# A change to a kernel

A Trainium2 kernel in raw Bass. Each change is traced through the code before it is run; then its result is given, and at the end why.

## The inputs

The reference program's inputs, by name, type and shape:

~~~text
L0_attn_x: float32 [2, 4096, 256]
L0_attn_weight_qkv: float32 [256, 768]
L0_attn_out_w: float32 [256, 256]
L0_attn_out_b: float32 [256]
L0_ffn_w1: float32 [1024, 256]
L0_ffn_b1: float32 [1024]
L0_ffn_w2: float32 [256, 1024]
L0_ffn_b2: float32 [256]
L1_attn_ln_gamma: float32 [256]
L1_attn_ln_beta: float32 [256]
L1_attn_W_up: float32 [256, 256]
L1_attn_b_up: float32 [256]
L1_attn_conv_w: float32 [128, 1, 3]
L1_attn_conv_b: float32 [128]
L1_attn_W_delta: float32 [128, 128]
L1_attn_b_delta: float32 [128]
L1_attn_W_B: float32 [128, 64]
L1_attn_W_C: float32 [128, 64]
L1_attn_A_log: float32 [128, 64]
L1_attn_D: float32 [128]
L1_attn_W_down: float32 [128, 256]
L1_attn_b_down: float32 [256]
L1_ffn_gate_w: float32 [16, 256]
L1_ffn_Wg: float32 [16, 512, 256]
L1_ffn_Wu: float32 [16, 512, 256]
L1_ffn_Wd: float32 [16, 256, 512]
L1_ffn_Ws_g: float32 [512, 256]
L1_ffn_Ws_u: float32 [512, 256]
L1_ffn_Ws_d: float32 [256, 512]
~~~

## The kernel

This version passes the check below. Parts that the changes do not touch are left out, as marked.

~~~python
from contextlib import ExitStack
import concourse.bass as bass
from concourse import mybir
F32 = mybir.dt.float32
F32R = mybir.dt.float32r
F16 = mybir.dt.float16
I32 = mybir.dt.int32
U32 = mybir.dt.uint32
ALU = mybir.AluOpType
ACT = mybir.ActivationFunctionType
AX_X = mybir.AxisListType.X
P = 128
BATCH = 2
SEQ = 4096
TOKENS = BATCH * SEQ
D = 256
DC = D // P
GROUP = 512
GT = GROUP // P
GROUPS = SEQ // GROUP
BANK = 512
# ... lines 22 to 25 left out
        self.engine, self.passed, self.base = engine, {}, {}
    def wait_ge(self, sem, value):
        if value > self.passed.get(sem.name, 0):
            self.engine.wait_ge(sem, self.base.get(sem.name, 0) + value)
            self.passed[sem.name] = value
    def count_on(self, sem, base):
        self.base[sem.name], self.passed[sem.name] = base, 0
class Stage:
    def __init__(self, nc, ctx, sems, name):
        self.nc, self.ctx, self.sems, self.name = nc, ctx, sems, name
    def sb(self, name, shape, dtype=F32):
        return self.ctx.enter_context(self.nc.sbuf_tensor(f"{name}_sb", shape, dtype))
    def ring(self, name, n, shape, dtype=F32):
        return [self.sb(f"{name}{i}", shape, dtype) for i in range(n)]
    def ps(self, name, shape):
        return self.ctx.enter_context(self.nc.psum_tensor(name, shape, F32))
    def sem(self, name):
        return self.sems.enter_context(self.nc.semaphore(f"{self.name}_{name}"))
    def sem_ring(self, name, n):
        return [self.sem(f"{name}{i}") for i in range(n)]
# ... lines 46 to 54 left out
    for _ in main:
# ... lines 56 to 69 left out
    for _ in main:
# ... lines 71 to 73 left out
def no_steps(n):
    for _ in range(n):
        yield
class Constants(Stage):
    def __init__(self, nc, ctx, sems):
        super().__init__(nc, ctx, sems, "consts")
# ... lines 80 to 91 left out
class Fence:
    def __init__(self, nc, sems):
        self.sem = sems.enter_context(nc.semaphore("stage_end"))
    def compute(self, e, w, stage):
        e.drain().then_inc(self.sem, 1)
        w.wait_ge(self.sem, 5 * stage)
    def queue(self, e, w, stage, landings):
        for sem, value in landings:
            w.wait_ge(sem, value)
        e.drain().then_inc(self.sem, 1)
        w.wait_ge(self.sem, 5 * stage)
class LayerNorm(Stage):
    def __init__(self, nc, ctx, sems, name):
        super().__init__(nc, ctx, sems, name)
        self.stats = self.sb(f"{name}_stats", [P, GT, 6])
        self.moments = self.sb(f"{name}_moments", [P, GT, 2])
        self.rstd = self.sb(f"{name}_rstd", [P, 2, GT])
        self.s_stats = self.sem("stats")
        self.s_moments = self.sem("moments")
# ... lines 111 to 113 left out
def norm_statistics_vector(e, w, k, src, call):
    n = len(src)
    w.wait_ge(k.s_normed, call * n)
    for j in range(n):
        e.bn_stats(k.stats[:, j, :], src[j]).then_inc(k.s_stats, 1)
        w.wait_ge(k.s_stats, call * n + j + 1)
        e.bn_aggr(k.moments[:, j, :], k.stats[:, j, :]).then_inc(k.s_moments, 1)
def norm_rstd_gpsimd(e, w, k, consts, n, call):
    w.wait_ge(k.s_moments, (call + 1) * n)
    e.tensor_scalar(k.rstd[:, 0, 0:n], k.moments[:, 0:n, 1], LN_EPS, None, ALU.add).then_inc(k.s_eps, 1)
# ... lines 124 to 126 left out
def norm_shift_gpsimd(e, w, k, n, call):
    e.tensor_scalar(k.shift[:, 0, 0:n], k.moments[:, 0:n, 0], -1.0, None, ALU.mult).then_inc(k.s_shift, 1)
# ... lines 129 to 131 left out
def norm_apply_vector(e, w, k, src, dst, call):
    w.wait_ge(k.s_rstd, call + 1)
    for j in range(len(src)):
        e.tensor_scalar(dst[j], src[j], k.moments[:, j, 0:1], k.rstd[:, 1, j:j + 1],
                        ALU.subtract, ALU.mult).then_inc(k.s_normed, 1)
class KeysValues(Stage):
    def __init__(self, nc, ctx, sems):
        super().__init__(nc, ctx, sems, "kv")
# ... lines 140 to 143 left out
HID_BANKS = 3
X_BUFFERS = 3
# ... lines 146 to 156 stand in the diff
BIAS_AT = FFN_LAG + 3
GATES_AT = FFN_LAG + 5
KEEPS = 5
class Layer0Weights(Stage):
    def __init__(self, nc, ctx, sems, a):
        super().__init__(nc, ctx, sems, "w0")
# ... lines 163 to 182 left out
    def raw_room(self, room, ffn):
        self.raw_w1T = room.sb("w1T_raw", [P, DC, self.hidden])
        self.raw_w2T = room.sb("w2T_raw", [P, self.hb, D])
        self.raw_qkv = room.sb("qkv_raw", [P, 3 * DC, D])
        self.raw_wo = room.sb("wo_raw", [P, DC, D])
        self.low = room.sb("low_band", [P, 3 * DC, P], F16)
        self.raw_w1 = ffn.g_out[0:2]
        flat = ffn.g_out[2][:, :, :].rearrange("p a b -> p (a b)")
        self.wk = flat[:, 0:DC * D].rearrange("p (c n) -> p c n", c=DC)
        self.wq_low = flat[:, 2 * D:3 * D].rearrange("p (c n) -> p c n", c=DC)
# ... lines 193 to 202 stand in the diff
SUM2_AT = 5
ALPHA2_AT = 6
VO_AT = 7
VO_OUT_AT = 8
def weights0_sync(e, w, k, a, n):
    if n == QKV_AT:
        e.dma_start(k.raw_qkv[:, :, :], a["qkvT"].rearrange("(c p) n -> p c n", p=P)).then_inc(k.s_qkv, 16)
        e.dma_start(k.raw_w1T[:, :, :], a["w1T"].rearrange("(c p) h -> p c h", p=P)).then_inc(k.s_w1T, 16)
        for half in range(2):
            rows = slice(half * GT * P, (half + 1) * GT * P)
            e.dma_start(k.raw_w1[half][:, :, :], a["w1"][rows, :].rearrange("(f p) d -> p f d", p=P)).then_inc(k.s_w1, 16)
# ... lines 214 to 233 left out
        for half in range(2):
# ... lines 235 to 282 left out
class Ffn0(Stage):
    def __init__(self, nc, ctx, sems):
# ... lines 285 to 295 left out
        self.ln = LayerNorm(nc, ctx, sems, "ln0")
        self.s_x = self.sem_ring("x_landed", X_BUFFERS)
        self.s_g_saved = self.sem_ring("g_saved", G_BUFFERS)
        self.s_turned = self.sem("turned")
# ... lines 300 to 313 left out
def ffn0_order(b, hidden, out, load, after, begin):
    first = b * GROUPS
# ... lines 316 to 327 left out
def ffn0_sync(e, w, k, wt, a, b, g_dram):
    x_dram = a["x"]
    def load(G, s):
        if s == 0:
            w.wait_ge(k.s_turned, 2 * (G - X_BUFFERS + 1))
            w.wait_ge(k.s_kv, KEEPS * (G - X_BUFFERS + 1))
            e.dma_start(k.x[G % X_BUFFERS][:, :, :], x_dram[G * GROUP:(G + 1) * GROUP, :].rearrange("(j p) d -> p j d", p=P)).then_inc(k.s_x[G % X_BUFFERS], 16)
# ... lines 335 to 342 left out
    ffn0_order(b, nothing, nothing, load, after, lambda n: weights0_sync(e, w, wt, a, n))
def ffn0_landings(k, b):
    n = (b + 1) * GROUPS
# ... lines 346 to 358 stand in the diff
        for j in (2 * half, 2 * half + 1):
# ... lines 360 to 368 stand in the diff
            w.wait_ge(k.s_xt_16, G + 1)
            w.wait_ge(k.s_xt_hi, 2 * G + 1)
            w.wait_ge(k.s_hid, 8 * (G - 1))
            e.tensor_tensor(k.xt_lo[G % 2][:, :], k.turn_bank[:, :], f32(k.xt_hi[G % 2][:, :]), ALU.subtract).then_inc(k.s_xt_lo, 1)
        if s == TURN1_AT + 2:
            cols = slice(G % GROUPS * GROUP, (G % GROUPS + 1) * GROUP)
            w.wait_ge(k.s_xt_hi, 2 * G + 2)
            e.tensor_tensor(kv.k_lo[:, cols], k.turn_bank[:, :], f32(kv.k_hi[:, cols]), ALU.subtract).then_inc(k.s_xt_lo, 1)
# ... lines 377 to 396 left out
def ffn0_gpsimd(e, w, k, wt, kv, consts, b):
    def keep(G):
# ... lines 399 to 401 left out
        w.wait_ge(k.ln.s_normed, GT * (G + 1))
# ... lines 403 to 409 left out
    def load(G, s):
        if s == LN_RSTD_AT:
            norm_rstd_gpsimd(e, w, k.ln, consts, GT, G)
        if s == KEEP_AT:
            keep(G)
        if s == TURN0_AT + 2:
            cols = slice(G % GROUPS * GROUP, (G % GROUPS + 1) * GROUP)
            w.wait_ge(k.s_xt_16, G + 1)
            e.tensor_scalar(kv.k16[:, cols], k.xt_16[G % 2][:, :], 1.0, 0.0, ALU.mult, ALU.add).then_inc(k.s_kv, 1)
# ... lines 419 to 425 left out
def ffn0_tensor(e, w, k, wt, kv, consts, b):
    def load(G, s):
        if s not in (TURN0_AT, TURN1_AT):
            return
        c, x = (TURN0_AT, TURN1_AT).index(s), k.x[G % X_BUFFERS]
        w.wait_ge(k.ln.s_normed, GT * (G + 1))
        w.wait_ge(k.s_xt_lo, 2 * G + c)
        w.wait_ge(consts.ready, CONSTS_READY)
        for j in range(GT):
            turned = e.transpose(k.turn_bank[:, j * P:(j + 1) * P], x[:, j, c * P:(c + 1) * P], consts.identity[:, :])
        turned.then_inc(k.s_turned, 1)
    def hidden(H):
        G, f = divmod(H, 8)
# ... lines 439 to 445 left out
        for n, part in enumerate(parts):
# ... lines 447 to 449 left out
        G, block = divmod(H, 8)
# ... lines 451 to 466 left out
def ffn0_scalar(e, w, k, wt, kv, b):
    def load(G, s):
        if s == TURN0_AT + 1:
            w.wait_ge(k.s_turned, 2 * G + 1)
            w.wait_ge(k.s_kv, KEEPS * (G - 1))
            e.activation(k.xt_16[G % 2][:, :], k.turn_bank[:, :], ACT.Copy).then_inc(k.s_xt_16, 1)
            w.wait_ge(k.s_hid, 8 * (G - 1))
            e.activation(k.xt_hi[G % 2][:, :], k.turn_bank[:, :], ACT.Copy).then_inc(k.s_xt_hi, 1)
        if s == TURN1_AT + 1:
            g = G % GROUPS
            w.wait_ge(k.s_turned, 2 * G + 2)
            e.activation(kv.k_hi[:, g * GROUP:(g + 1) * GROUP], k.turn_bank[:, :], ACT.Copy).then_inc(k.s_xt_hi, 1)
# ... lines 479 to 505 left out
STEPS = TILES * KEY_CHUNKS
# ... lines 507 to 511 left out
        self.y_bank = self.ps("ybank", [P, BANK])
# ... lines 513 to 524 left out
        self.xn = self.sb("xn_out_b", [P, D])
        self.ln = LayerNorm(nc, ctx, sems, "ln1")
# ... lines 527 to 534 left out
        self.s_turned = self.sem("turned")
# ... lines 536 to 552 left out
        self.s_xn = self.sem("xn_saved")
# ... lines 554 to 561 left out
WEIGHTS = 3 * (EXPERTS + 1)
# ... lines 563 to 567 left out
def attention_order(b, scores, running_max, exponentials, turn, values, accumulate, queries, residual):
    first, last = b * STEPS, (b + 1) * STEPS - 1
# ... lines 570 to 716 left out
        for half in range(2 if t < WEIGHTS else 0):
# ... lines 718 to 728 left out
def attention_tensor(e, w, k, wt, kv, consts, b):
    def scores(i, half):
        t, c = divmod(i, KEY_CHUNKS)
        G = t // GT
# ... lines 733 to 755 left out
    def turn(i, half):
# ... lines 757 to 759 left out
        for j in range(4):
            kb = 4 * half + j
            turned = e.transpose(k.pt[n % 2][:, j * P:(j + 1) * P], k.p[i % 2][:, kb * P:(kb + 1) * P], consts.identity[:, :])
# ... lines 763 to 776 left out
    def residual(t):
# ... lines 778 to 782 left out
        for c in range(DC):
            turned = e.transpose(k.misc[:, c * P:(c + 1) * P], acc[:, c * P:(c + 1) * P], consts.identity[:, :])
# ... lines 785 to 823 left out
CHUNK = 512
CHUNKS = SEQ // CHUNK
ALL_CHUNKS = BATCH * CHUNKS
INNER = 128
STATES = 64
# ... lines 829 to 834 left out
class ScanWeights(Stage):
    def __init__(self, nc, ctx, sems):
        super().__init__(nc, ctx, sems, "w1")
# ... lines 838 to 854 left out
        self.a = self.sb("a_neg", [P, STATES])
        self.select = self.sb("select_state", [P, STATES], F32R)
        self.vectors = self.sem("vectors")
        self.landed = self.sem("landed")
        self.s_a = self.sem("a")
        self.s_hi = self.sem("hi")
# ... lines 861 to 866 stand in the diff
            self.raw_delta = room.sb("wdelta_raw", [P, INNER])
            self.raw_bc = room.sb("bc_raw", [P, 2, 2, STATES])
            self.raw_down = room.sb("down_raw", [P, D])
            self.raw_select = room.sb("select_raw", [P, STATES])
def scan_weights_sync(e, w, k, a):
    col = lambda ap: ap.rearrange("(c p) -> p c", p=P)
    for dst, src in ((k.gamma, col(a["ln_gamma"])), (k.beta, col(a["ln_beta"])), (k.b_up, col(a["b_up"])),
                     (k.conv_w, a["conv_w"]), (k.conv_b, col(a["conv_b"])), (k.b_delta, col(a["b_delta"])),
                     (k.skip, col(a["D"])), (k.a, a["A_log"]), (k.b_down, a["b_down"].rearrange("(o d) -> o d", o=1))):
        e.dma_start(dst[:, :], src, allow_slow_non_contiguous=True).then_inc(k.vectors, 16)
    e.dma_start(k.raw_up[:, :, :], a["W_up"].rearrange("(c p) n -> p c n", p=P)).then_inc(k.landed, 16)
    e.dma_start(k.raw_delta[:, :], a["W_delta"]).then_inc(k.landed, 16)
    for m, name in enumerate(("W_B", "W_C")):
        for twice in range(2):
            e.dma_start(k.raw_bc[:, m, twice, :], a[name]).then_inc(k.landed, 16)
    e.dma_start(k.raw_down[:, :], a["W_down"]).then_inc(k.landed, 16)
def scan_weights_landings(k):
    return [(k.vectors, 16 * 9), (k.landed, 16 * 7)]
def scan_weights_scalar(e, w, k):
    w.wait_ge(k.vectors, 16 * 9)
    e.activation(k.a[:, :], k.a[:, :], ACT.Exp).then_inc(k.s_a, 1)
def scan_weights_gpsimd(e, w, k):
    e.memset(k.raw_select[:, :], 0.0).then_inc(k.s_select, 1)
    for half in range(2):
        w.wait_ge(k.s_select, half + 1)
        e.affine_select(out=k.raw_select[:, :], in_=k.raw_select[:, :], compare_op=ALU.not_equal, fill=1.0,
                        base=-STATES * half, pattern=[[-1, STATES]], channel_multiplier=1).then_inc(k.s_select, 1)
def scan_weights_tensor(e, w, k, bank):
    w.wait_ge(k.vectors, 16 * 9)
    w.wait_ge(k.landed, 16 * 7)
    for half in range(2):
        for c in range(DC):
            last = e.matmul(bank[:, half:half + 1], k.raw_up[:, c, half * INNER:(half + 1) * INNER], k.beta[:, c:c + 1],
                            start=(c == 0), stop=(c == DC - 1))
    last.then_inc(k.s_shift, 1)
def scan_weights_vector(e, w, k, bank, consts):
    w.wait_ge(k.s_a, 1)
    e.tensor_scalar(k.a[:, :], k.a[:, :], -1.0, None, ALU.mult)
    w.wait_ge(k.landed, 16 * 7)
    w.wait_ge(k.vectors, 16 * 9)
    w.wait_ge(consts.ready, CONSTS_READY)
    for tap in range(3):
        e.tensor_scalar(k.taps[:, tap, :], consts.identity[:, :], k.conv_w[:, tap:tap + 1], None, ALU.mult)
    w.wait_ge(k.s_shift, 1)
    e.tensor_tensor(k.b_up[:, :], bank[:, 0:DC], k.b_up[:, :], ALU.add)
    for c in range(DC):
        e.tensor_scalar(k.raw_up[:, c, :], k.raw_up[:, c, :], k.gamma[:, c:c + 1], None, ALU.mult).then_inc(k.s_scaled, 1)
    w.wait_ge(k.s_scaled, DC)
    raw = (k.raw_up[:, :, :], k.raw_delta[:, :], k.raw_bc[:, :, :, :].rearrange("p m t n -> p m (t n)"), k.raw_down[:, :])
    hi = (k.up_hi[:, :, :], k.delta_hi[:, :], k.bc_hi[:, :, :], k.down_hi[:, :])
    lo = (k.up_lo[:, :, :], k.delta_lo[:, :], k.bc_lo[:, :, :], k.down_lo[:, :])
    for n in range(4):
        e.tensor_copy(hi[n], raw[n]).then_inc(k.s_hi, 1)
# ... lines 920 to 926 stand in the diff
        self.banks = [self.ps(f"layer1_bank{i}", [P, BANK]) for i in range(n)]
# ... lines 928 to 941 left out
    def wait_filled(self, w, *key):
        w.wait_ge(self.filled(*key), self.order[key] // len(self.banks) + 1)
    def wait_emptied(self, w, *key):
# ... lines 945 to 950 stand in the diff
CONV_AT = 19
DELTA_AT = 24
DU_AT = 33
B_AT = 33
C_AT = 35
PREPARE_STEPS = 38
PAIRS_AT = (5, 7)
DOWN_STEPS = 10
def part(table, step):
    return table.index(step) if step in table else None
# ... lines 961 to 966 left out
class Scan(Stage):
    def __init__(self, nc, ctx, sems, y_bank, decay_banks, c_bank):
        super().__init__(nc, ctx, sems, "scan")
        self.y_bank, self.decay_banks, self.c_bank = y_bank, decay_banks, c_bank
        pair = [P, PAIR, CHUNK]
        one = [P, CHUNK]
        self.xn = self.sb("scan_xn", [P, GT, D])
# ... lines 974 to 983 left out
        self.b_out = self.sb("scan_b_out", [STATES, CHUNK])
# ... lines 985 to 991 left out
        self.ln = LayerNorm(nc, ctx, sems, "ln_scan")
        self.ln.shift = self.sb("ln_scan_shift", [P, 2, GT])
        self.ln.s_shift = self.sem("ln_shift")
        self.s_xn = self.sem("xn_landed")
# ... lines 996 to 1008 left out
        self.s_b_saved = self.sem("b_saved")
# ... lines 1010 to 1037 left out
def scan_order(prepare, load_residual, load_b, broadcast_c, drive, recur, decay, read_out, add_up, keep, down):
    yield from prepare(0)
    helpers = Helpers()
    for i in range(-B_AHEAD, ITEMS + LAG + 1):
# ... lines 1042 to 1071 left out
            if m == PAIRS - 1:
                helpers.down.insert(0, down(c))
# ... lines 1074 to 1085 stand in the diff
    def rows(dram, c, pair):
        first = c * CHUNK + pair * 2 * P
        return dram[first:first + 2 * P, :].rearrange("(j p) d -> p j d", p=P)
    def load_residual(c):
        for pair in range(GT // 2):
            w.wait_ge(k.s_out[pair], 32 * c)
            e.dma_start(k.out[pair][:, :, :], rows(xn_dram, c, pair)).then_inc(k.s_out[pair], 16)
    def load_b(i):
        c, m = divmod(i, PAIRS)
        w.wait_ge(k.s_b_saved, 16 * (c + 1))
        w.wait_ge(k.s_drive, i - B_BUFFERS + 1)
        e.dma_start(k.b_wide[i % B_BUFFERS][:, :, :], b_dram[c][m * PAIR:(m + 1) * PAIR, :].partition_broadcast(P)).then_inc(k.s_b[i % B_BUFFERS], 16)
    def down(c):
        for s in range(DOWN_STEPS):
            pair = part(PAIRS_AT, s - 2)
            if pair is not None:
                fills.wait_emptied(w, "down", c, pair)
                e.dma_start(rows(s_dram, c, pair), k.out[pair][:, :, :]).then_inc(k.s_out[pair], 16)
            yield
    yield from scan_order(prepare, load_residual, load_b, nothing, nothing, nothing, nothing, nothing, nothing, nothing, down)
# ... lines 1106 to 1112 stand in the diff
        for j in range(2 * half, 2 * half + 2):
            e.bn_stats(k.ln.stats[:, j, :], k.xn[:, j, :]).then_inc(k.ln.s_stats, 1)
            w.wait_ge(k.ln.s_stats, GT * c + j + 1)
            e.bn_aggr(k.ln.moments[:, j, :], k.ln.stats[:, j, :]).then_inc(k.ln.s_moments, 1)
    def turned_lower(c, ci):
# ... lines 1118 to 1120 left out
        e.tensor_tensor(k.yt_lo[:, ci, :], fills.bank("turned", c, ci), f32(k.yt_hi[:, ci, :]),
                        ALU.subtract).then_inc(fills.emptied("turned", c, ci), 1)
# ... lines 1123 to 1126 left out
    def delta(c):
        X, C = k.temp[3][:, :], k.temp[2][:, :]
        w.wait_ge(k.s_soft, SOFT * (c + 1))
        w.wait_ge(k.s_decay, STATES * (c - 1))
# ... lines 1131 to 1133 left out
    def c_lower(c):
        s = k.cc[c % 2]
        w.wait_ge(k.s_bc_hi, c + 1)
        e.tensor_tensor(s[STATES:P, :], fills.bank("bc", c, 1)[STATES:P, :], f32(s[STATES:P, :]),
# ... lines 1138 to 1143 stand in the diff
            if ci is not None:
                turned_lower(c, ci)
            if s == LEFT_AT and c % CHUNKS == 0:
                head(c)
            if s == DELTA_AT + 7:
                delta(c)
            if s == C_AT + 1:
                c_lower(c)
            yield
    def recur(S):
        i, j = divmod(S, PAIR)
        c, n = divmod(S, STATES)
        w.wait_ge(k.s_decay, S + 1)
        w.wait_ge(k.s_drive, i + 1)
# ... lines 1158 to 1167 left out
    def skip(c):
        w.wait_ge(k.s_y, STATES * (c + 1))
        w.wait_ge(k.s_delta, min(c + 2, ALL_CHUNKS))
        w.wait_ge(k.s_g_lo, c)
        e.scalar_tensor_tensor(k.temp[3][:, :], k.u[c % 2][:, :], wt.skip[:, 0:1], k.y_bank[:, :], ALU.mult, ALU.add).then_inc(k.s_skip, 1)
# ... lines 1173 to 1186 left out
def scan_gpsimd(e, w, k, fills, wt, consts):
# ... lines 1188 to 1206 left out
    def delta_u(c):
        w.wait_ge(k.s_delta, c + 1)
        fills.wait_emptied(w, "conv", c)
        w.wait_ge(k.s_drive, PAIRS * (c - 1))
# ... lines 1211 to 1216 stand in the diff
            if s == CONV_AT + 3:
                u_lower(c)
            if s == DELTA_AT + 2:
                one_and_z(c)
            if s == DELTA_AT + 4:
                lost(c)
            if s == DELTA_AT + 6:
                found(c)
            if s == DU_AT:
                delta_u(c)
            yield
    def drive(i):
        c = i // PAIRS
        w.wait_ge(k.s_b[i % B_BUFFERS], 16 * (i // B_BUFFERS + 1))
        w.wait_ge(k.s_du, c + 1)
        w.wait_ge(k.s_scan, PAIR * (i - DRIVE_BUFFERS + 1))
        e.tensor_tensor(k.drive[i % DRIVE_BUFFERS][:, :, :], k.b_wide[i % B_BUFFERS][:, :, :],
                        k.du[c % 2][:, :].unsqueeze(1).broadcast_to([P, PAIR, CHUNK]), ALU.mult).then_inc(k.s_drive, 1)
# ... lines 1235 to 1248 left out
    yield from scan_order(prepare, nothing, nothing, nothing, drive, nothing, nothing, nothing, nothing, nothing, down)
def scan_tensor(e, w, k, fills, wt, consts):
    def turned(c, ci):
        w.wait_ge(k.ln.s_normed, GT * (c + 1))
        bank = fills.take(w, "turned", c, ci)
        for j in range(GT):
            last = e.transpose(bank[:, j * P:(j + 1) * P], k.xn[:, j, ci * P:(ci + 1) * P], consts.identity[:, :])
        last.then_inc(fills.filled("turned", c, ci), 1)
# ... lines 1257 to 1262 stand in the diff
            e.matmul(bank, wt.up_hi[:, ci, cols], k.yt_lo[:, ci, :], start=False, stop=False)
            last = e.matmul(bank, wt.up_lo[:, ci, cols], k.yt_hi[:, ci, :], start=False, stop=(ci == DC - 1))
        last.then_inc(fills.filled(what, c), 1)
    def conv(c):
        fills.wait_emptied(w, "left", c)
        bank = fills.take(w, "conv", c)
        for tap in range(3):
            last = e.matmul(bank, wt.taps[:, tap, :], k.left[:, tap:tap + CHUNK], start=(tap == 0), stop=(tap == 2))
# ... lines 1271 to 1277 left out
    def b_and_c(c, m):
        cols = slice(0, STATES if m == 0 else P)
# ... lines 1280 to 1285 stand in the diff
            if s == LEFT_AT:
                up(c, "left", slice(0, INNER))
            if s == RIGHT_AT:
                up(c, "gate", slice(INNER, 2 * INNER))
            if s == CONV_AT:
                conv(c)
            if s == DELTA_AT:
                from_u(c, wt.delta_hi[:, :], wt.delta_lo[:, :], "delta", c)
            if s == B_AT:
                b_and_c(c, 0)
            if s == C_AT:
                b_and_c(c, 1)
            yield
    def broadcast_c(i):
        c, m = divmod(i, PAIRS)
        fills.wait_emptied(w, "bc", c, 1)
        w.wait_ge(k.s_ch, i)
        for j in range(PAIR):
            n = m * PAIR + j
            last = e.matmul(k.c_bank[:, j, :], wt.select[:, n:n + 1].broadcast_to([P, P]), k.cc[c % 2][:, :], start=True, stop=True)
        last.then_inc(k.s_c, 1)
    def add_up(S):
        i, j = divmod(S, PAIR)
        c, n = divmod(S, STATES)
# ... lines 1310 to 1312 left out
        e.matmul(k.y_bank[:, :], consts.identity[:, :], k.ch[i % CH_BUFFERS][:, j, :], start=(n == 0), stop=(n == STATES - 1)).then_inc(k.s_y, 1)
# ... lines 1314 to 1332 left out
def scan_scalar(e, w, k, fills, wt):
    A, B, C, X = (t[:, :] for t in k.temp)
    def apply(c, half):
        w.wait_ge(k.ln.s_shift, 2 * c + 2)
        w.wait_ge(k.s_xn, 16 * (c + 1))
        for j in range(2 * half, 2 * half + 2):
            e.activation(k.xn[:, j, :], k.xn[:, j, :], ACT.Identity, bias=k.ln.shift[:, 1, j:j + 1],
                         scale=k.ln.rstd[:, 1, j:j + 1]).then_inc(k.ln.s_normed, 1)
    def turned_upper(c, ci):
        fills.wait_filled(w, "turned", c, ci)
        if c > 0:
            fills.wait_filled(w, "gate", c - 1)
        e.activation(k.yt_hi[:, ci, :], fills.bank("turned", c, ci), ACT.Copy).then_inc(k.s_yt_hi, 1)
    def left(c):
# ... lines 1347 to 1350 left out
            fills.wait_emptied(w, "left", c - 1)
# ... lines 1352 to 1357 stand in the diff
    def right(c):
# ... lines 1359 to 1368 left out
    def u_upper(c):
        fills.wait_emptied(w, "conv", c)
        if c > 0:
            fills.wait_filled(w, "bc", c - 1, 1)
# ... lines 1373 to 1391 left out
    def b_out(c):
        fills.wait_filled(w, "bc", c, 0)
        w.wait_ge(k.s_b_saved, 16 * c)
        e.activation(k.b_out[:, :], fills.bank("bc", c, 0)[0:STATES, :], ACT.Copy).then_inc(fills.emptied("bc", c, 0), 1)
    def c_upper(c):
        fills.wait_filled(w, "bc", c, 1)
        w.wait_ge(k.s_c, PAIRS * (c - 1))
# ... lines 1399 to 1404 stand in the diff
            if ci is not None:
# ... lines 1406 to 1420 left out
            if s == B_AT + 1:
                b_out(c)
            if s == C_AT + 1:
                c_upper(c)
            yield
    def decay(S):
        c, n = divmod(S, STATES)
        w.wait_ge(k.s_delta, c + 1)
        w.wait_ge(k.s_scan, S - DECAY_BANKS + 1)
        e.activation(k.decay_banks[S % DECAY_BANKS][:, :], k.delta[c % 2][:, :], ACT.Exp, scale=wt.a[:, n:n + 1]).then_inc(k.s_decay, 1)
    def keep(i):
        m = i % PAIRS
        w.wait_ge(k.s_scan, PAIR * (i + 1))
        e.activation(k.state[:, m * PAIR:(m + 1) * PAIR], k.h[i % H_BUFFERS][:, :, CHUNK - 1], ACT.Copy).then_inc(k.s_kept, 1)
    def gated_upper(c):
        w.wait_ge(k.s_gated, c + 1)
        fills.wait_filled(w, "bc", min(c + 1, ALL_CHUNKS - 1), 1)
# ... lines 1438 to 1445 left out
    yield from scan_order(prepare, nothing, nothing, nothing, nothing, nothing, decay, nothing, nothing, keep, down)
CAPACITY = 2 * SEQ // EXPERTS
LISTS = BATCH * EXPERTS
SLOT_TILES = CAPACITY // P
HIDDEN = 512
HB = HIDDEN // P
# ... lines 1452 to 1459 stand in the diff
PICK_BITS = 3
# ... lines 1461 to 1463 left out
LOGITS_AT = 13
# ... lines 1465 to 1478 left out
        self.rate = SHARED_RATE
class Experts(Stage):
    def __init__(self, nc, ctx, sems):
        super().__init__(nc, ctx, sems, "moe")
# ... lines 1483 to 1491 left out
        with ExitStack() as tmp:
            room = Stage(nc, tmp, sems, "chosen")
            self.scores = room.sb("moe_scores", [P, LISTS, SEQ // P])
            with ExitStack() as inner:
                self.shared_room(Stage(nc, inner, sems, "shared"))
            with ExitStack() as inner:
                self.choose_room(Stage(nc, inner, sems, "choose"))
        with ExitStack() as tmp:
            room = Stage(nc, tmp, sems, "experts")
# ... lines 1501 to 1508 left out
        self.s_gate_raw = self.sem("gate_raw_landed")
# ... lines 1510 to 1517 left out
        self.s_made = self.sem("made")
# ... lines 1519 to 1523 left out
        self.gate_raw = room.sb("gate_raw", [P, DC, EXPERTS])
# ... lines 1525 to 1536 left out
        self.above, self.equal, self.rank, self.tmp = (room.sb(name, full) for name in ("above", "equal", "rank", "tmp"))
# ... lines 1538 to 1546 left out
def moe_order(pace, prepare, shared, choose, experts):
    yield from prepare
    yield from pipeline(range(ALL_GROUPS), shared)
    pace.rate = CHOOSE_RATE
    yield from choose
    pace.rate = MOE_RATE
    yield from pipeline(range(ALL_GROUPS, BLOCKS), experts)
def prepare_steps():
    yield from no_steps(3)
CHOOSE_STEPS = SCORE_BITS + 1 + 4 + 1 + 4 + 1 + 1 + 2 * (LISTS + 1) + 1
def moe_sync(e, w, k, fills, a, pace, xn_dram, acc_dram, list_dram, w_dram):
    def load(q):
        if q >= 2:
# ... lines 1560 to 1577 stand in the diff
            keep(q, pair)
    def choose():
        yield from no_steps(CHOOSE_STEPS - 1)
        wait_lists(w, fills)
        for kind in range(2):
            e.dma_start(list_dram[kind].rearrange("l (a c) -> a l c", a=ROWS16),
                        k.reset[kind * ROWS16:(kind + 1) * ROWS16, :, :]).then_inc(k.s_lists, 16)
        w.wait_ge(k.s_lists, 32)
        slots = lambda kind: list_dram[kind].rearrange("l (p j) -> p l j", p=P)
        as_lists = lambda ap: ap.rearrange("p (l j) -> p l j", j=SLOT_TILES)
        e.dma_start(as_lists(k.tmp[:, 0:SLOT_TILES, :].rearrange("p a b -> p (a b)")), slots(0)).then_inc(k.s_back, 16)
        e.dma_start(as_lists(k.weight[:, :]), slots(1)).then_inc(k.s_back, 16)
        yield
    def fetch(r):
# ... lines 1592 to 1596 left out
        for half, slot in enumerate((k.w_hi[r % 4], k.w_lo[r % 4])):
            e.dma_start(f32(slot[:, :]), w_dram[half][r]).then_inc(k.s_w[r % 4], 16)
    def routed(q, s):
# ... lines 1600 to 1604 left out
def moe_landings(k):
    each = 16 * ALL_GROUPS
    return [(k.s_x[0], each // 2), (k.s_x[1], each // 2), (k.s_saved[0], each), (k.s_saved[1], each),
            (k.s_gather[0], 64 * LISTS // 2), (k.s_gather[1], 64 * LISTS // 2), (k.s_scatter[0], 32 * LISTS),
            (k.s_scatter[1], 32 * LISTS), (k.s_gate_raw, 16), (k.s_lists, 32), (k.s_back, 32)] + [
        (sem, 32) for sem in k.s_ws] + [(sem, 32 * 3 * EXPERTS // 4) for sem in k.s_w]
# ... lines 1611 to 1632 left out
def moe_scalar(e, w, k, fills, pace):
# ... lines 1634 to 1671 left out
    def choose():
        yield from no_steps(CHOOSE_STEPS - 1 - 2 * LISTS)
        for l in range(LISTS):
            yield
            yield
            fills.wait_filled(w, "list", l)
            e.activation(k.reset[0:2 * ROWS16, l, :], fills.bank("list", l)[0:2 * ROWS16, 0:COLS32], ACT.Copy).then_inc(fills.emptied("list", l), 1)
        yield
# ... lines 1680 to 1699 left out
    def shared(q, s):
        block(q, s)
        j = part(DOWN_AT, s - 1)
        if s == LOGITS_AT + 2:
            exponentials(q)
        if s == LOGITS_AT + 4:
            scores(q)
        if j is not None:
            keep(q, j)
    def routed(q, s):
        block(q, s)
        j = part(DOWN_AT, s - 1)
        if j is not None:
# ... lines 1713 to 1720 stand in the diff
        e.tensor_tensor(k.gate_lo[:, :, :], k.gate_raw[:, :, :], f32(k.gate_hi[:, :, :]), ALU.subtract).then_inc(k.s_gate_w, 1)
    def lower(q, f):
# ... lines 1723 to 1726 left out
    def choose():
        wait_down(w, fills, ALL_GROUPS - 1)
        w.wait_ge(k.s_scores, ALL_GROUPS)
        e.affine_select(out=k.below[:, :], in_=consts.ones[:, :], compare_op=ALU.is_gt, fill=0.0,
                        base=0, pattern=[[1, P]], channel_multiplier=-1).then_inc(k.s_made, 1)
        e.memset(k.reset[:, :, :], 1.0).then_inc(k.s_made, 1)
        w.wait_ge(k.s_made, 2)
        e.memset(k.reset[:, :, 0:1], 0.0).then_inc(k.s_made, 1)
        e.iota(k.row_i[:, :], [[P, BATCH * TILES]], base=0, channel_multiplier=1).then_inc(k.s_made, 1)
        e.iota(k.iota_i[:, :], [[1, COLS32]], base=0, channel_multiplier=0).then_inc(k.s_made, 1)
# ... lines 1737 to 1753 left out
    def gather(x, j):
# ... lines 1755 to 1760 left out
        e.indirect_dma_start(k.x[x % 2][:, j, :], None, xn_dram,
                             indirect((b * EXPERTS + expert) * SLOT_TILES + j)).then_inc(k.s_gather[x % 2], 16)
    def scatter(q, j):
# ... lines 1764 to 1768 left out
            w.wait_ge(k.s_scatter[p], 32 * (x - 1))
# ... lines 1770 to 1775 stand in the diff
    def routed(q, s):
        h, j = part(UP_AT, s - 3), part(DOWN_AT, s - 2)
        if s < SLOT_TILES:
            gather(q - ALL_GROUPS, s)
        if h is not None:
# ... lines 1781 to 1787 stand in the diff
        if q > 1:
# ... lines 1789 to 1803 left out
    def choose():
# ... lines 1805 to 1808 left out
        w.wait_ge(k.s_made, 5)
# ... lines 1810 to 1813 left out
        for r in range(SCORE_BITS):
# ... lines 1815 to 1818 left out
            e.tensor_tensor(all_of(k.tmp), all_of(k.scores), over_lists(k.trial[:, :].bitcast(F32)), ALU.is_ge).then_inc(k.s_pick, 1)
            w.wait_ge(k.s_pick, at + 2)
            e.tensor_reduce(k.count[:, :], all_of(k.tmp), AX_X, ALU.add).then_inc(k.s_pick, 1)
# ... lines 1822 to 1848 left out
                e.tensor_tensor(rank, rank, before, ALU.add).then_inc(fills.emptied("before", what, half), 1)
# ... lines 1850 to 1870 left out
        as_int, part = k.tmp[:, :, :].bitcast(I32), k.above[:, :, :].bitcast(I32)
# ... lines 1872 to 1904 left out
    def shared(q, s):
# ... lines 1906 to 1911 left out
def moe_tensor(e, w, k, fills, consts, pace):
    def turn(q, c):
# ... lines 1914 to 1919 left out
        for j in range(GT):
            turned = e.transpose(bank[:, j * P:(j + 1) * P], k.x[q % 2][:, j, c * P:(c + 1) * P], consts.identity[:, :])
# ... lines 1922 to 1977 left out
    def shared(q, s):
# ... lines 1979 to 1985 left out
    def choose():
# ... lines 1987 to 2020 left out
class Combine(Stage):
    def __init__(self, nc, ctx, sems, attn):
# ... lines 2023 to 2033 left out
        sems = [sem for sem, _ in used]
        self.s_x, self.s_s, self.s_m = sems[0:5], sems[5:9], sems[9:13]
        self.s_silu, self.s_mult, self.s_add = sems[13:16]
def combine_bases(w, k):
    for sem, base in k.bases:
# ... lines 2039 to 2041 left out
def combine_sync(e, w, k, x1_dram, s_dram, moe_dram, out_dram):
    combine_bases(w, k)
    def load(g):
        w.wait_ge(k.s_silu, g - 3)
        e.dma_start(k.m[g % 4][:, :, :], final_rows(moe_dram, g)).then_inc(k.s_m[g % 4], 16)
        w.wait_ge(k.s_mult, g - 3)
        e.dma_start(k.s[g % 4][:, :, :], final_rows(s_dram, g)).then_inc(k.s_s[g % 4], 16)
        w.wait_ge(k.s_x[g % 5], 32 * (g // 5))
        e.dma_start(k.x[g % 5][:, :, :], final_rows(x1_dram, g)).then_inc(k.s_x[g % 5], 16)
# ... lines 2051 to 2075 left out
LAYER0_INPUTS = ("x", "qkvT", "woT", "out_b", "w1", "w1T", "b1", "w2T", "b2")
LAYER1_INPUTS = ("ln_gamma", "ln_beta", "W_up", "b_up", "conv_w", "conv_b", "W_delta", "b_delta", "W_B", "W_C", "A_log", "D",
# ... lines 2078 to 2085 stand in the diff
    finish(moe)
def two_layers(nc, a, out_dram):
    scratch = lambda name, shape: nc.dram_tensor(name, shape, F32, kind="Internal").ap()
    g_dram = scratch("g_scratch", [TOKENS, D])
    x1_dram = scratch("x1_scratch", [TOKENS, D])
    xn_dram = scratch("xn1_scratch", [TOKENS, D])
    s_dram = scratch("s_scratch", [TOKENS, D])
    acc_dram = scratch("moe_scratch", [TOKENS, D])
    b_dram = scratch("b_scratch", [ALL_CHUNKS, STATES, CHUNK])
    list_dram = scratch("list_scratch", [2, LISTS, CAPACITY])
    w_dram = [scratch(f"w_{half}_scratch", [WEIGHTS, P, 1024]) for half in ("hi", "lo")]
    with ExitStack() as ctx:
        consts = Constants(nc, ctx, ctx)
        fence = Fence(nc, ctx)
# ... lines 2100 to 2107 left out
        with ExitStack() as stage:
            w1 = ScanWeights(nc, stage, ctx)
            room = Stage(nc, stage, ctx, "layer1")
            y_bank = room.ps("y_bank", [P, BANK])
            decay_banks = [room.ps(f"decay_bank{i}", [P, CHUNK]) for i in range(DECAY_BANKS)]
            c_bank = room.ps("c_pair", [P, PAIR, CHUNK])
            fills = Fills(nc, stage, ctx, 2)
            scan = Scan(nc, stage, ctx, y_bank, decay_banks, c_bank)
            moe = Experts(nc, stage, ctx)
        with ExitStack() as stage:
            combine = Combine(nc, stage, ctx, attn)
        def tensor(e):
            w, pace = Waits(e), Pace()
            for b in range(BATCH):
                ffn0_tensor(e, w, ffn, w0, kv, consts, b)
# ... lines 2123 to 2132 stand in the diff
                ffn0_scalar(e, w, ffn, w0, kv, b)
# ... lines 2134 to 2143 stand in the diff
            for b in range(BATCH):
                ffn0_vector(e, w, ffn, w0, kv, b)
# ... lines 2146 to 2155 stand in the diff
            constants_gpsimd(e, w, consts)
            for b in range(BATCH):
                ffn0_gpsimd(e, w, ffn, w0, kv, consts, b)
# ... lines 2159 to 2168 stand in the diff
                ffn0_sync(e, w, ffn, w0, a, b, g_dram)
# ... lines 2170 to 2179 stand in the diff
        block.tensor(tensor)
        block.scalar(scalar)
# ... lines 2182 to 2184 left out
def kernel(**inputs):
    import numpy as np
    import concourse.bacc as bacc
    from concourse.bass_utils import run_bass_kernel_spmd
# ... lines 2189 to 2235 left out
~~~

## The check

Each version is built for the chip and then run in the instruction-level simulator with its race detector on. The run must end, and the outputs must be finite and agree with the reference within bounds. A version can fail by a data race, a semaphore race, a deadlock, NaN or inf, wrong values, a read of memory that it has not written, or a refusal by the build. The simulator fills memory that was never written with NaN and refuses most reads of bytes that still belong to an earlier tile. The race detector takes semaphore waits and drains, with what follows from them, as order. Queue order serves between TensorE's matmuls and transposes, except in the row-tile case below; on another engine it does not order a compute instruction's write after an earlier compute instruction's read, whatever the distance. It also counts as data races, when nothing orders them, two engines on one PSUM bank and 32-partition quadrant, reads included; two matmuls from different row tiles of one tiling mode into one bank and quadrant; and two Pool instructions in which different Q7 cores both read or both write the same 16 partitions, the cores being counted from each operand's start partition. A wait on an engine's compute instruction covers its earlier compute instructions. Most reads of SBUF or PSUM bytes last written under another tensor's name are refused, padding included.

## Change 1, to the kernel above

~~~diff
--- before.py
+++ after.py
@@ -146,11 +146,11 @@
 G_BUFFERS = 4
 SLOTS = FFN_LAG + 1
 ALL_HID = 8 * GROUPS
-LN_STATS_AT = (2, 3, 4, 5)
-LN_RSTD_AT = 6
-LN_APPLY_AT = (9, 10)
-KEEP_AT = 11
-TURN0_AT = 13
+LN_STATS_AT = (8, 9)
+LN_RSTD_AT = 10
+LN_APPLY_AT = (12, 13)
+KEEP_AT = 13
+TURN0_AT = 14
 TURN1_AT = 17
 GROUP_LEAD = 22
 SCALE_AT = (FFN_LAG + 1, FFN_LAG + 2)
@@ -193,10 +193,10 @@
         self.wv_low = flat[:, 3 * D:4 * D].rearrange("p (c n) -> p c n", c=DC)
 QKV_AT = -GROUP_LEAD
 LATER_AT = QKV_AT + 9
-LOW_AT = -15
-M_AT = -14
+LOW_AT = -13
+M_AT = -12
 SIGN1_AT = -16
-ALPHA1_AT = -2
+ALPHA1_AT = -9
 SIGN2_AT = 1
 M_OUT_AT = 2
 ABS2_AT = 3
@@ -346,13 +346,14 @@
     return [(sem, 16 * len(range(i, n, X_BUFFERS))) for i, sem in enumerate(k.s_x)] + [
         (sem, 16 * n // G_BUFFERS) for sem in k.s_g_saved]
 def ffn0_vector(e, w, k, wt, kv, b):
-    def statistics(G, j):
+    def statistics(G, half):
         x = k.x[G % X_BUFFERS]
         w.wait_ge(k.s_x[G % X_BUFFERS], 16 * (G // X_BUFFERS + 1))
         w.wait_ge(k.ln.s_normed, GT * G)
-        e.bn_stats(k.ln.stats[:, j, :], x[:, j, :]).then_inc(k.ln.s_stats, 1)
-        w.wait_ge(k.ln.s_stats, GT * G + j + 1)
-        e.bn_aggr(k.ln.moments[:, j, :], k.ln.stats[:, j, :]).then_inc(k.ln.s_moments, 1)
+        for j in (2 * half, 2 * half + 1):
+            e.bn_stats(k.ln.stats[:, j, :], x[:, j, :]).then_inc(k.ln.s_stats, 1)
+            w.wait_ge(k.ln.s_stats, GT * G + j + 1)
+            e.bn_aggr(k.ln.moments[:, j, :], k.ln.stats[:, j, :]).then_inc(k.ln.s_moments, 1)
     def apply(G, half):
         x = k.x[G % X_BUFFERS]
         w.wait_ge(k.ln.s_rstd, G + 1)
@@ -360,9 +361,9 @@
             e.tensor_scalar(x[:, j, :], x[:, j, :], k.ln.moments[:, j, 0:1], k.ln.rstd[:, 1, j:j + 1],
                             ALU.subtract, ALU.mult).then_inc(k.ln.s_normed, 1)
     def load(G, s):
-        j, half = part(LN_STATS_AT, s), part(LN_APPLY_AT, s)
-        if j is not None:
-            statistics(G, j)
+        first, half = part(LN_STATS_AT, s), part(LN_APPLY_AT, s)
+        if first is not None:
+            statistics(G, first)
         if half is not None:
             apply(G, half)
         if s == TURN0_AT + 2:
@@ -861,6 +862,7 @@
         self.s_select = self.sem("select")
         self.s_shift = self.sem("beta_through_up")
         self.s_scaled = self.sem("gamma_in_up")
+        self.s_made = self.sem("made")
         with ExitStack() as tmp:
             room = Stage(nc, tmp, sems, "w1_tmp")
             self.raw_up = room.sb("up_raw", [P, DC, D])
@@ -920,7 +922,7 @@
         w.wait_ge(k.s_hi, n + 1)
         e.tensor_tensor(lo[n], raw[n], f32(hi[n]), ALU.subtract)
     w.wait_ge(k.s_select, 3)
-    e.tensor_copy(k.select[:, :], k.raw_select[:, :])
+    e.tensor_copy(k.select[:, :], k.raw_select[:, :]).then_inc(k.s_made, 1)
 class Fills(Stage):
     def __init__(self, nc, ctx, sems, n):
         super().__init__(nc, ctx, sems, "fills")
@@ -945,6 +947,7 @@
         w.wait_ge(self.emptied(*key), self.order[key] // len(self.banks) + 1)
 STATISTICS_AT = (4, 5)
 APPLY_AT = (8, 9)
+WEIGHTS_AT = 9
 TURNED_AT = (10, 11)
 LEFT_AT = 15
 RIGHT_AT = 17
@@ -1074,12 +1077,15 @@
         helpers.step()
         yield
     helpers.end_down()
-def scan_sync(e, w, k, fills, xn_dram, s_dram, b_dram):
+def scan_sync(e, w, k, fills, wt, a, xn_dram, s_dram, b_dram):
     def prepare(c):
         if c > 0:
             fills.wait_filled(w, "turned", c - 1, DC - 1)
         e.dma_start(k.xn[:, :, :], xn_dram[c * CHUNK:(c + 1) * CHUNK, :].rearrange("(j p) d -> p j d", p=P)).then_inc(k.s_xn, 16)
-        yield from no_steps(B_AT + 2)
+        yield
+        if c == 0:
+            scan_weights_sync(e, w, wt, a)
+        yield from no_steps(B_AT + 1)
         fills.wait_emptied(w, "bc", c, 0)
         e.dma_start(b_dram[c], k.b_out[:, :]).then_inc(k.s_b_saved, 16)
         yield from no_steps(PREPARE_STEPS - B_AT - 2)
@@ -1106,7 +1112,7 @@
 def scan_landings(k):
     return [(k.s_xn, 16 * ALL_CHUNKS), (k.s_out[0], 32 * ALL_CHUNKS), (k.s_out[1], 32 * ALL_CHUNKS), (k.s_b_saved, 16 * ALL_CHUNKS)] + [
         (sem, 16 * len(range(n, ITEMS, B_BUFFERS))) for n, sem in enumerate(k.s_b)]
-def scan_vector(e, w, k, fills, wt):
+def scan_vector(e, w, k, fills, wt, consts):
     def statistics(c, half):
         w.wait_ge(k.s_xn, 16 * (c + 1))
         w.wait_ge(k.ln.s_normed, GT * c)
@@ -1138,6 +1144,8 @@
                         ALU.subtract).then_inc(fills.emptied("bc", c, 1), 1)
     def prepare(c):
         for s in range(PREPARE_STEPS):
+            if c == 0 and s == WEIGHTS_AT + 1:
+                scan_weights_vector(e, w, wt, k.y_bank, consts)
             half, ci = part(STATISTICS_AT, s), part(TURNED_AT, s - 1)
             if half is not None:
                 statistics(c, half)
@@ -1211,6 +1219,8 @@
         e.tensor_tensor(k.du[c % 2][:, :], k.delta[c % 2][:, :], k.u[c % 2][:, :], ALU.mult).then_inc(k.s_du, 1)
     def prepare(c):
         for s in range(PREPARE_STEPS):
+            if c == 0 and s == 0:
+                scan_weights_gpsimd(e, w, wt)
             if s == STATISTICS_AT[1] + 1:
                 norm_rstd_gpsimd(e, w, k.ln, consts, GT, c)
                 norm_shift_gpsimd(e, w, k.ln, GT, c)
@@ -1257,6 +1267,7 @@
     def up(c, what, cols):
         for ci in range(DC):
             fills.wait_emptied(w, "turned", c, ci)
+        w.wait_ge(wt.s_made, 1)
         bank = fills.take(w, what, c)
         for ci in range(DC):
             e.matmul(bank, wt.up_hi[:, ci, cols], k.yt_hi[:, ci, :], start=(ci == 0), stop=False)
@@ -1280,6 +1291,8 @@
         from_u(c, wt.bc_hi[:, m, cols], wt.bc_lo[:, m, cols], "bc", c, m)
     def prepare(c):
         for s in range(PREPARE_STEPS):
+            if c == 0 and s == WEIGHTS_AT:
+                scan_weights_tensor(e, w, wt, k.y_bank)
             ci = part(TURNED_AT, s)
             if ci is not None:
                 turned(c, ci)
@@ -1352,6 +1365,7 @@
         if c % CHUNKS:
             e.activation(k.left[:, 0:2], k.left[:, CHUNK:CHUNK + 2], ACT.Copy).then_inc(k.s_head, 1)
         fills.wait_filled(w, "left", c)
+        w.wait_ge(wt.s_made, 1)
         w.wait_ge(k.s_head, c - c // CHUNKS)
         e.activation(k.left[:, 2:2 + CHUNK], fills.bank("left", c), ACT.Identity,
                      bias=wt.b_up[:, 0:1]).then_inc(fills.emptied("left", c), 1)
@@ -1399,6 +1413,8 @@
         e.activation(k.cc[c % 2][:, :], fills.bank("bc", c, 1), ACT.Copy).then_inc(k.s_bc_hi, 1)
     def prepare(c):
         for s in range(PREPARE_STEPS):
+            if c == 0 and s == WEIGHTS_AT:
+                scan_weights_scalar(e, w, wt)
             half, ci = part(APPLY_AT, s), part(TURNED_AT, s - 1)
             if half is not None:
                 apply(c, half)
@@ -1452,8 +1468,9 @@
 ROWS16, COLS32 = 16, 32
 SCORE_BITS = 30
 CHOOSE_RATE = 1.3
-SHARED_RATE = 1.06
-MOE_RATE = 1.07
+BEGIN_RATE = 2.2
+SHARED_RATE = 0.98
+MOE_RATE = 0.97
 ALL_GROUPS = TOKENS // GROUP
 BLOCKS_OF = (DC, DC, HB)
 BLOCKS = ALL_GROUPS + LISTS
@@ -1560,18 +1577,19 @@
             fills.wait_filled(w, "moe_turned", q - 2, DC - 1)
         e.dma_start(k.x[q % 2][:, :, :], xn_dram[q * GROUP:(q + 1) * GROUP, :].rearrange("(j p) d -> p j d", p=P)).then_inc(k.s_x[q % 2], 16)
     def prepare():
+        e.dma_start(k.gate_raw[:, :, :], a["gateT"].rearrange("(c p) n -> p c n", p=P)).then_inc(k.s_gate_raw, 16)
+        load(0)
         for kind in range(3):
             for half, slot in enumerate((k.ws_hi[kind], k.ws_lo[kind])):
                 e.dma_start(f32(slot[:, :]), w_dram[half][3 * EXPERTS + kind]).then_inc(k.s_ws[kind], 16)
             yield
-        e.dma_start(k.gate_raw[:, :, :], a["gateT"].rearrange("(c p) n -> p c n", p=P)).then_inc(k.s_gate_raw, 16)
     def keep(q, pair):
         fills.wait_emptied(w, "moe_down", q, 2 * pair)
         fills.wait_emptied(w, "moe_down", q, 2 * pair + 1)
         rows = acc_dram[q * GROUP + pair * 2 * P:q * GROUP + (pair + 1) * 2 * P, :]
         e.dma_start(rows.rearrange("(j p) d -> p j d", p=P), k.out[pair][:, :, :]).then_inc(k.s_saved[pair], 16)
     def shared(q, s):
-        if s == 0:
+        if s == 0 and q > 0:
             load(q)
         pair = part((DOWN_AT[1] + 2, DOWN_AT[3] + 2), s)
         if pair is not None:
@@ -1713,8 +1731,7 @@
             weigh(q, j)
     yield from moe_order(pace, prepare_steps(), shared, choose(), routed)
 def moe_gpsimd(e, w, k, fills, consts, pace, xn_dram, acc_dram):
-    def prepare():
-        yield from prepare_steps()
+    def gate_weights():
         w.wait_ge(k.s_gate_raw, 16)
         e.tensor_scalar(k.gate_hi[:, :, :], k.gate_raw[:, :, :], 1.0, 0.0, ALU.mult, ALU.add).then_inc(k.s_gate_w, 1)
         w.wait_ge(k.s_gate_w, 1)
@@ -1770,6 +1787,8 @@
         e.indirect_dma_start(acc_dram, indirect((b * EXPERTS + expert) * SLOT_TILES + j),
                              k.out[pair][:, j % 2, :], None, compute_op=ALU.add).then_inc(k.s_scatter[pair], 16)
     def shared(q, s):
+        if q == 0 and s == LOGITS_AT - 2:
+            gate_weights()
         h = part(UP_AT, s - 3)
         if h is not None:
             lower(q, h)
@@ -1781,7 +1800,7 @@
             lower(q, h)
         if j is not None:
             scatter(q, j)
-    yield from moe_order(pace, prepare(), shared, choose(), routed)
+    yield from moe_order(pace, prepare_steps(), shared, choose(), routed)
 def moe_vector(e, w, k, fills, pace):
     def turn(q, c):
         w.wait_ge(k.s_xt_hi, DC * q + c + 1)
@@ -2078,8 +2097,8 @@
                  "W_down", "b_down", "gateT", "WgT", "WuT", "WdT", "Ws_gT", "Ws_uT", "Ws_dT")
 def layer1_steps(scan, moe, pace):
     due = 0.0
-    for _ in scan:
-        due += pace.rate
+    for n, _ in enumerate(scan):
+        due += BEGIN_RATE if n < PREPARE_STEPS else pace.rate
         while due >= 1.0:
             next(moe, None)
             due -= 1.0
@@ -2123,10 +2142,8 @@
                 fence.compute(e, w, 1 + 2 * b)
                 attention_tensor(e, w, attn, w0, kv, consts, b)
                 fence.compute(e, w, 2 + 2 * b)
-            scan_weights_tensor(e, w, w1, y_bank)
+            layer1_steps(scan_tensor(e, w, scan, fills, w1, consts), moe_tensor(e, w, moe, fills, consts, pace), pace)
             fence.compute(e, w, 5)
-            layer1_steps(scan_tensor(e, w, scan, fills, w1, consts), moe_tensor(e, w, moe, fills, consts, pace), pace)
-            fence.compute(e, w, 6)
         def scalar(e):
             w, pace = Waits(e), Pace()
             for b in range(BATCH):
@@ -2134,10 +2151,8 @@
                 fence.compute(e, w, 1 + 2 * b)
                 attention_scalar(e, w, attn, b)
                 fence.compute(e, w, 2 + 2 * b)
-            scan_weights_scalar(e, w, w1)
+            layer1_steps(scan_scalar(e, w, scan, fills, w1), moe_scalar(e, w, moe, fills, pace), pace)
             fence.compute(e, w, 5)
-            layer1_steps(scan_scalar(e, w, scan, fills, w1), moe_scalar(e, w, moe, fills, pace), pace)
-            fence.compute(e, w, 6)
             combine_scalar(e, w, combine)
         def vector(e):
             w, pace = Waits(e), Pace()
@@ -2146,10 +2161,8 @@
                 fence.compute(e, w, 1 + 2 * b)
                 attention_vector(e, w, attn, w0, b)
                 fence.compute(e, w, 2 + 2 * b)
-            scan_weights_vector(e, w, w1, y_bank, consts)
+            layer1_steps(scan_vector(e, w, scan, fills, w1, consts), moe_vector(e, w, moe, fills, pace), pace)
             fence.compute(e, w, 5)
-            layer1_steps(scan_vector(e, w, scan, fills, w1), moe_vector(e, w, moe, fills, pace), pace)
-            fence.compute(e, w, 6)
             combine_vector(e, w, combine)
         def gpsimd(e):
             w, pace = Waits(e), Pace()
@@ -2159,10 +2172,8 @@
                 fence.compute(e, w, 1 + 2 * b)
                 attention_gpsimd(e, w, attn, consts, b)
                 fence.compute(e, w, 2 + 2 * b)
-            scan_weights_gpsimd(e, w, w1)
+            layer1_steps(scan_gpsimd(e, w, scan, fills, w1, consts), moe_gpsimd(e, w, moe, fills, consts, pace, xn_dram, acc_dram), pace)
             fence.compute(e, w, 5)
-            layer1_steps(scan_gpsimd(e, w, scan, fills, w1, consts), moe_gpsimd(e, w, moe, fills, consts, pace, xn_dram, acc_dram), pace)
-            fence.compute(e, w, 6)
         def sync(e):
             w, pace = Waits(e), Pace()
             for b in range(BATCH):
@@ -2170,10 +2181,8 @@
                 fence.queue(e, w, 1 + 2 * b, ffn0_landings(ffn, b) + weights0_landings(w0))
                 attention_sync(e, w, attn, b, a, g_dram, x1_dram, xn_dram, w_dram)
                 fence.queue(e, w, 2 + 2 * b, attention_landings(attn, b))
-            scan_weights_sync(e, w, w1, a)
-            fence.queue(e, w, 5, scan_weights_landings(w1))
-            layer1_steps(scan_sync(e, w, scan, fills, xn_dram, s_dram, b_dram), moe_sync(e, w, moe, fills, a, pace, xn_dram, acc_dram, list_dram, w_dram), pace)
-            fence.queue(e, w, 6, scan_landings(scan) + moe_landings(moe))
+            layer1_steps(scan_sync(e, w, scan, fills, w1, a, xn_dram, s_dram, b_dram), moe_sync(e, w, moe, fills, a, pace, xn_dram, acc_dram, list_dram, w_dram), pace)
+            fence.queue(e, w, 5, scan_weights_landings(w1) + scan_landings(scan) + moe_landings(moe))
             combine_sync(e, w, combine, x1_dram, s_dram, acc_dram, out_dram)
             e.drain()
         block = ctx.enter_context(nc.Block())
~~~

### Trace

Step 1. The hunks, in order.
- Layer 0 timing: `LN_STATS_AT = (8, 9)`, rstd 10, apply (12, 13), keep 13, TURN0 14. `LOW_AT`, `M_AT` and `ALPHA1_AT` become -13, -12 and -9.
- `ffn0_vector.statistics` takes a half and loops over two tiles (stats, moments, s_stats, s_moments).
- `ScanWeights` gains `s_made`, incremented by the last vector copy into `k.select`.
- `WEIGHTS_AT = 9`. `scan_weights_*` are called inside the scan's `prepare(0)`: sync after its step 0, gpsimd at 0, tensor and scalar at 9, vector at 10.
- `up` and `left` wait for `s_made`.
- `gateT` and `load(0)` move to the front of the MoE `prepare`. `gate_weights` moves to `LOGITS_AT - 2` of q = 0.
- The fence between the weights and the scan is removed; the final layer-1 fence is renumbered from 6 to 5, and its queue landings now include `scan_weights_landings`.

Step 2. Statistics counts in layer 0. For G=0, half 0 issues j=0,1 and half 1 issues j=2,3. Each bn_aggr waits `GT * G + j + 1`, which is 1, 2, 3, 4; for G=7 it is 29 to 32. The rstd step waits `(call + 1) * n` = 4 for G=0, produced at slots 8 and 9, and gpsimd asks at 10. Counts agree with the old four-slot form.

Step 3. Layer 0 slots. Are the two apply slots 12 and 13 ahead of the turn at 14? `ffn0_tensor` waits `s_normed >= GT * (G + 1)`, and keep does the same, so keep sharing slot 13 is guarded by the semaphore. TURN0 at 14 gives xt_16/xt_hi at 15 and xt_lo at 16. TURN1 at 17 waits `s_xt_lo >= 2G + 1`, incremented at 16. The order of slots stays monotone.

Step 4. `LOW_AT`, `M_AT`, `ALPHA1_AT`. The bodies that use them are left out, so whether alpha at -9 still meets its producer cannot be read. SIGN1 at -16 stays ahead of alpha, and LOW stays one ahead of M.

Step 5. Fence numbers. Each engine makes 1+2b and 2+2b for b=0,1, which is 1 to 4, then 5. The wait is 5*5 = 25, and five engines give five increments each. It matches, and sync still adds the 9*16 and 7*16 landings before it.

Step 6. PSUM: is `y_bank` free for the beta product? `scan_weights_tensor` writes columns 0 and 1, and vector reads `bank[:, 0:DC]` after `s_shift`. The next writer is `add_up`, on tensor. Tensor passes `w.wait_ge(wt.s_made, 1)` in `up(0, "left")` at step 15, and s_made comes from a vector instruction later than that read. A wait on an engine's compute instruction covers its earlier compute instructions, so this closes.

Step 7. The weights' readers. Tensor's `up_hi/up_lo` are read after s_made. The taps are read in `conv`, later on tensor. Scalar's `b_up` is read after its own s_made wait. `wt.a` is read in decay, later on scalar than `left`. `wt.select` is used by broadcast_c after the same tensor wait. `k.skip` is read by vector, which waited for `vectors` itself. All hold.

Step 8. Raw staging memory. With the fence gone, who owns those bytes while the staging runs? The constructor still has
`with ExitStack() as tmp:` / `room = Stage(nc, tmp, sems, "w1_tmp")` / `self.raw_up = room.sb("up_raw", [P, DC, D])`.
The room closes at the end of the constructor, so its bytes are handed back before `scan = Scan(nc, stage, ctx, y_bank, decay_banks, c_bank)` allocates. Between the two, the printed lines allocate only PSUM (`y_bank`, decay banks, `c_pair`, the Fills banks). The first SBUF tensor of Scan is `self.xn = self.sb("scan_xn", [P, GT, D])`.

Step 9. Bytes per partition. raw_up is 2*256*4 = 2048, raw_delta 512, raw_bc 2*2*64*4 = 1024, raw_down 1024, raw_select 256; together 4864. scan_xn is 4*256*4 = 4096. Released space taken up again from the same end puts scan_xn over all of raw_up, raw_delta and raw_bc, and half of raw_down: offsets 0-2047, 2048-2559, 2560-3583 and 3584-4095. The remainder, with raw_select at 4608-4863, lies under the next Scan tensors. Fills' unseen lines could hold an SBUF tensor of their own, but it too would take these bytes and would only shift the overlap.

Step 10. Order of the accesses. Sync in prepare(0) issues
`e.dma_start(k.xn[:, :, :], xn_dram[...]).then_inc(k.s_xn, 16)`,
then after one yield `scan_weights_sync`: nine vector loads, then `e.dma_start(k.raw_up[:, :, :], ...).then_inc(k.landed, 16)`. There is no wait on s_xn or on anything else between them. Could the queue order them? The Trainium skill's page on DMA says two DMAs on one queue are not ordered, and only the completion semaphore orders them. So two writes reach the same SBUF bytes unordered.

Step 11. Is there a second pair? Vector's `statistics(0, 0)` at step 4 waits `s_xn >= 16` and reads `k.xn`, and nothing orders that against the raw_up DMA. Scalar's `apply` writes k.xn in place at steps 8 and 9, while tensor reads raw_up at step 9 after `landed`. Vector scales raw_up in place at step 10, and tensor transposes k.xn at 10 and 11. None of these is separated by a semaphore that names the other tensor. Before the change `fence.queue(e, w, 5, scan_weights_landings(w1))` and the compute fences kept the two uses apart; that block is removed and nothing replaces it.

Step 12. Correction to how this might show. Reading xn after raw_up landed would also be a read of bytes last written under another name. That depends on arrival, while the unordered DMA pair exists on every schedule and comes first.

Step 13. MoE side. `load(0)` in prepare loads k.x[0], and `shared` then skips q = 0, so the s_x count is unchanged. `gate_raw` goes into the shared room on sync, and gpsimd waits 16. `s_gate_w` is produced at slot 11 of q=0, before logits at 13. Rates are equal on all engines, as `enumerate(scan)` steps in each. `BEGIN_RATE` covers n < 38 and is the same for all.

Step 14. Weighing. The layer-0 shifts, fence arithmetic, PSUM bank and s_made coverage close. The raw staging tensors still live in a released room that Scan's buffers cover, and they are now written while those buffers are in use. The first meeting is the xn load against the raw_up load, both writes, with no wait between. The forecast is a data race in SBUF; a refused stale read and wrong values rank behind it. What remains open is only the allocator's placement.

Verdict before the run: it fails with a data race (chance of passing: 10 in 100).

### Result

The version failed with a data race.

~~~text
RaceCondition: Single-core race (core 0)
WRITE(up_raw_sb) without proper synchronization with prior op READ(scan_xn_sb) which is DVE instruction #2670, but this WRITE is only synchronized with DVE instructions through #2669. The current op is SDMA packets on HWDGE queue of SP (qSPDynamicHW) engines 0,1,2,3,4,5,6,7,8,9,10,11,12,13,14,15 (#466 on engine 0).
Prior Instruction I-38844 : DVE BNStats wait:S[scan_xn_landed]>=16 out=[dt.float32@ln_scan_stats_sb_set:[[24, 128], [1, 6]]] in=[dt.float32@scan_xn_sb_set:[[1024, 128], [1, 256]]]  update:S[ln_scan_stats]++1
Current Instruction I-52320 :  SP DMACopy out=[dt.float32@up_raw_sb_set:[[512, 128], [256, 2], [1, 256]]] in=[dt.float32@W_up_set:[[256, 128], [32768, 2], [1, 256]]] queue=qSPDynamicHW mode=Copy oob_is_err=True cce_op=AluOpType.bypass single_packet=False ant_dge_precooked=True  update:S[w1_landed]+=16
~~~

## Trying a fix

Step 11 names this pair: DVE #2670 is the `bn_stats` of `statistics(0, 0)`, behind `scan_xn_landed` >= 16, and SP #466 is the `W_up` load into `up_raw_sb`, ordered only through DVE #2669. The staging needs bytes that stay idle until `s_made`.

~~~diff
--- before.py
+++ after.py
@@ -864,11 +864,14 @@
         self.s_scaled = self.sem("gamma_in_up")
         self.s_made = self.sem("made")
-        with ExitStack() as tmp:
-            room = Stage(nc, tmp, sems, "w1_tmp")
-            self.raw_up = room.sb("up_raw", [P, DC, D])
-            self.raw_delta = room.sb("wdelta_raw", [P, INNER])
-            self.raw_bc = room.sb("bc_raw", [P, 2, 2, STATES])
-            self.raw_down = room.sb("down_raw", [P, D])
-            self.raw_select = room.sb("select_raw", [P, STATES])
+    def raw_room(self, b_wide):
+        flat, other = (t[:, :, :].rearrange("p a b -> p (a b)") for t in b_wide[0:2])
+        delta_at = DC * D
+        bc_at = delta_at + INNER
+        select_at = bc_at + 4 * STATES
+        self.raw_up = flat[:, 0:delta_at].rearrange("p (c n) -> p c n", c=DC)
+        self.raw_delta = flat[:, delta_at:bc_at]
+        self.raw_bc = flat[:, bc_at:select_at].rearrange("p (m t n) -> p m t n", m=2, t=2)
+        self.raw_select = flat[:, select_at:select_at + STATES]
+        self.raw_down = other[:, 0:D]
 def scan_weights_sync(e, w, k, a):
     col = lambda ap: ap.rearrange("(c p) -> p c", p=P)
@@ -1099,4 +1102,5 @@
     def load_b(i):
         c, m = divmod(i, PAIRS)
+        w.wait_ge(wt.s_made, 1)
         w.wait_ge(k.s_b_saved, 16 * (c + 1))
         w.wait_ge(k.s_drive, i - B_BUFFERS + 1)
@@ -2133,4 +2137,5 @@
             fills = Fills(nc, stage, ctx, 2)
             scan = Scan(nc, stage, ctx, y_bank, decay_banks, c_bank)
+            w1.raw_room(scan.b_wide)
             moe = Experts(nc, stage, ctx)
         with ExitStack() as stage:
~~~

The raw weights become views of `b_wide`, whose first load now waits for `s_made`; that vector copy follows every staging read. No SBUF is added. One buffer holds 3840 bytes of staging and the next 1024, which fits if `PAIR` is at least 2 and `B_BUFFERS` at least 2; both are likely but not printed. The other risk is a later fault in the early MoE start, which the first message could have hidden. Chance of passing: 77 in 100.

The patched version deadlocked.

~~~text
DeadlockException: Deadlock detected!
simulate(): machine quiescent with 20 timeline(s) still parked — deadlock:
  Core 0: ACT waits for PE, PE waits for ACT.
  Core 0: ACT is stuck at I-26931 (EventSemaphore, just before kernel.py:1680): fills_filled0 (Sem184) is 11 and must be >= 12. PE I-12753 (Matmult, kernel.py:1979) would add 1, but comes 5 instructions after I-12748, where PE is stuck; 4
~~~

### A second try, on top of the first

The `up_raw_sb` race is gone; a deadlock that it hid now shows. ACT needs `fills_filled0` at 12 and has 11; PE's adding matmul, I-12753, comes 5 instructions after I-12748, where PE waits for ACT. The message is cut after that. Lines 1680 and 1979 likely lie in `moe_scalar` and `moe_tensor`. By `order // 2 + 1`, 12 is fill 22, early in the stage. Two banks serve both streams. `BEGIN_RATE` 2.2 runs two or three MoE steps per scan step, up to step 37. A scan fill then keeps a bank while MoE fills the other and asks for this one; ACT likely waits for that MoE fill before the scan step that empties the bank. The head start must end before `TURNED_AT` 10, the first scan fill.

~~~diff
--- before.py
+++ after.py
@@ -2103,5 +2103,5 @@
     due = 0.0
     for n, _ in enumerate(scan):
-        due += BEGIN_RATE if n < PREPARE_STEPS else pace.rate
+        due += BEGIN_RATE if n < WEIGHTS_AT else pace.rate
         while due >= 1.0:
             next(moe, None)
~~~

Scan steps 0 to 8 take no bank, so 2.2 there only runs MoE in its own order, 19 steps. From step 9 on the rate is 0.98, at most one MoE step between two scan steps, and the first empty gap falls beyond step 37. Later gaps without a MoE step, and `CHOOSE_RATE` 1.3 at a new alignment, could still cross two fills; how long each bank is held is not printed. Chance of passing: 69 in 100.

The patched version passed the check.

The runs confirm that both reported faults are gone; no run was on a chip. The race is cured; the deadlock's exact order was guessed from left-out lines. In "The head start must end before `TURNED_AT` 10", "must" is untested. Given up is head start: 48 MoE steps instead of 83 by scan step 37. The added `s_made` wait in `load_b` was not tested alone. By the printed code the older wait on `s_b_saved` already leads back to `s_made`, through `b_out` and the wait in `up`, so the move to `b_wide` is what cures the race.

## Why change 1 failed

Separate names do not mean separate bytes: a closed `ExitStack` room hands its bytes to later tensors, so two accesses to those bytes, one through each name, need an order when at least one of them writes. The rule comes from the message, read with the code's allocation scopes. Before the change, the layer-1 weights had their own fence, and the scan began after it. A chip would be exposed too (not run): the skill's overview calls unsynchronized concurrent access to the same memory a real hazard, and the weights could overwrite `xn`, or `xn` the weights.

The second fault is a cycle of waits. Where two instruction streams share a ring of banks, no engine may wait for a fill that needs a bank which the same engine empties only later in its own order. Equal rates on all engines give one common order of steps; they do not show that this order is free of such a cycle. The runs bear out that shortening the head start removes it; which fills met is left open.

The trace in hindsight. The forecast was right about the first failure. Steps 8 and 9 found the released room and the overlap of its 4864 bytes with the 4096 of `scan_xn`; step 11 names the reported pair. Step 12 is right that the two DMA writes have no wait between them, but its "comes first" is false, and step 14 repeats it as "The first meeting is the xn load against the raw_up load": the message reports a vector read against the `raw_up` write. Placement was an inference over left-out lines; the result settles that the two tensors overlap. Step 13 checks counts and equal rates but not the order in which two streams take and empty two banks, so the trace missed the deadlock that the race hid. In the patched version the staging is part of `b_wide`, under the same tensors' names, which leaves the stale read no ground there. Step 14 counts the layer-0 shifts as closed although step 4 could not read the bodies that use them, and its "What remains open is only the allocator's placement" is false: those bodies and the order of the shared banks were open too. Step 13's shared room for `gate_raw` rested on left-out lines.

To carry over. When a fence between two phases is removed, check the scope of every temporary buffer of the earlier phase: a tensor from a closed ExitStack room may share bytes with a later tensor, and the fence may have been its only protection. When the pace of two streams changes, also walk the order in which they take and empty the banks they share.
